# A change to a kernel

A Trainium2 kernel in Tile. Each change is traced through the code before it is run; then its result is given, and at the end why.

## The inputs

From the reference program:

~~~python
kernel_name = 'mk_gnn_preln_d4_gnn_r16_1c521f'
~~~

The reference program's inputs, by name, type and shape:

~~~text
x: float32 [3125, 256]
src: int32 [103125]
dst: int32 [103125]
edge_attr_18: float32 [103125, 18]
edge_attr_64: float32 [103125, 64]
edge_type_8: int32 [103125]
edge_weight: float32 [103125]
L0_gnn_Wqkv: float32 [256, 512]
L0_gnn_bqkv: float32 [512]
L0_gnn_Wk_rpe: float32 [18, 128]
L0_gnn_bk_rpe: float32 [128]
L0_gnn_Wq_rpe: float32 [18, 128]
L0_gnn_bq_rpe: float32 [128]
L1_gnn_Wq: float32 [256, 256]
L1_gnn_bq: float32 [256]
L1_gnn_Wk: float32 [256, 256]
L1_gnn_bk: float32 [256]
L1_gnn_Wv: float32 [256, 256]
L1_gnn_bv: float32 [256]
L1_gnn_We: float32 [64, 32]
L1_gnn_be: float32 [32]
L1_gnn_Wo: float32 [256, 256]
L1_gnn_bo: float32 [256]
L1_gnn_ln1_g: float32 [256]
L1_gnn_ln1_b: float32 [256]
L1_gnn_ln2_g: float32 [256]
L1_gnn_ln2_b: float32 [256]
L1_gnn_W1: float32 [256, 1024]
L1_gnn_b1: float32 [1024]
L1_gnn_W2: float32 [1024, 256]
L1_gnn_b2: float32 [256]
L1_gnn_alpha: float32 [1]
L1_gnn_beta: float32 [1]
L2_gnn_weight: float32 [8, 256, 256]
L2_gnn_gamma: float32 [256]
L2_gnn_beta: float32 [256]
L3_gnn_W: float32 [256, 256]
L3_gnn_attn_l: float32 [4, 64]
L3_gnn_attn_r: float32 [4, 64]
L3_gnn_bias: float32 [256]
~~~

## The kernel

This version passes the check below. Parts that the changes do not touch are left out, as marked.

~~~python
import numpy as np
import concourse.bacc as bacc
import concourse.bass as bass
import concourse.tile as tile
from concourse import mybir
from concourse.bass_utils import run_bass_kernel_spmd
F32 = mybir.dt.float32
F32R = mybir.dt.float32r
BF16 = mybir.dt.bfloat16
I32 = mybir.dt.int32
I16 = mybir.dt.int16
AF = mybir.ActivationFunctionType
OP = mybir.AluOpType
AX = mybir.AxisListType
PSUM = bass.MemoryType.PSUM
DRAM = bass.MemoryType.DRAM
N, E, D = 3125, 103125, 256
NB, B = 125, 25
CT = 34
CAP = 128 * CT
EP = E + CAP
HT = 806
HG = 269
BIG = 1.0e30
EW = 128 * 840
RW = 400
def run(steps):
    while True:
        try:
            next(steps)
        except StopIteration as e:
            return e.value
class Active:
    def __init__(self):
        self.steps = []
    def add(self, steps, first=False):
        self.steps.insert(0 if first else len(self.steps), steps)
    def advance(self):
        for a in list(self.steps):
            if next(a, 0) is not None:
                self.steps.remove(a)
class Gnn:
    def __init__(self, tc, I, O):
        self.tc, self.nc, self.I, self.O = tc, tc.nc, I, O
        self.behind = []
    def pool(self, name, bufs, space=None):
        return (self.tc.tile_pool(name=name, bufs=bufs, space=space) if space
                else self.tc.tile_pool(name=name, bufs=bufs))
    def rstd(self, pool, mv, P=NB, tag=""):
# ... lines 50 to 57 left out
        nc.vector.scalar_tensor_tensor(nm, mv[:, 0:1], -1.0, rs, op0=OP.mult, op1=OP.mult)
        return rs, nm
    def pause(self, n):
        for _ in range(n):
# ... lines 62 to 73 left out
    def transpose(self, pool, ps, x, name, gb=None, tag="tp"):
        nc = self.nc
        p = ps.tile([128, 2, NB], F32, name=tag)
        for k in range(2):
            nc.tensor.transpose(p[:, k], x[:, k * 128:(k + 1) * 128], self.ident[:NB, :NB])
        yield from self.pause(2)
        t = pool.tile([128, 2, NB], F32, name=name)
        if gb is None:
            nc.scalar.copy(t, p)
        else:
            for k in range(2):
                nc.scalar.activation(t[:, k], p[:, k], AF.Identity, scale=gb[:, 0, k:k + 1], bias=gb[:, 1, k:k + 1])
        return t
# ... lines 87 to 91 left out
    def split(self, hilo, x):
        nc = self.nc
        nc.scalar.copy(hilo[:, 0], x)
        nc.vector.tensor_sub(hilo[:, 1], x, hilo[:, 0].bitcast(F32))
    def split3(self, pool, parts, x, scale=1.0):
# ... lines 97 to 101 left out
        nc.vector.scalar_tensor_tensor(r, x, scale, parts[:, 0], op0=OP.mult, op1=OP.subtract)
        yield
        nc.scalar.copy(parts[:, 1], r)
        yield
        yield
        nc.vector.tensor_sub(parts[:, 2], r, parts[:, 1])
    def bcast_row(self, t, src):
        P, n = t.shape
        self.nc.sync.dma_start(t, bass.AP(tensor=src.tensor, offset=src.offset, ap=[[0, P], [1, n]]))
    def columns(self, pool, name, g, b):
        t = pool.tile([128, 2, 2], F32, name=name)
        self.nc.sync.dma_start(t[:, 0], g.rearrange("(k p) -> p k", p=128))
        self.nc.sync.dma_start(t[:, 1], b.rearrange("(k p) -> p k", p=128))
        return t
    def load_w(self, t, w):
        self.nc.sync.dma_start(t, w.rearrange("(k p) n -> p k n", p=128))
    def run(self, upto=4):
        tc, nc = self.tc, self.nc
# ... lines 120 to 128 stand in the diff
            with cmp.Else():
                self.l0_edges()
                self.l0_attend()
                if upto > 1:
                    self.l1()
                if upto > 2:
                    self.l2()
                if upto > 3:
                    self.l3()
                else:
                    self.nc.sync.dma_start(self.O["out"], (self.X1, self.X2, self.X3)[upto - 1])
    def constants(self):
        nc, c = self.nc, self.c
        self.iota_f = c.tile([128, 128], F32, name="iota_f")
        nc.gpsimd.iota(self.iota_f, pattern=[[1, 128]], base=0, channel_multiplier=0,
                       allow_small_or_imprecise_dtypes=True)
        self.iota_p = c.tile([128, 1], F32, name="iota_p")
        nc.gpsimd.iota(self.iota_p, pattern=[[0, 1]], base=0, channel_multiplier=1,
                       allow_small_or_imprecise_dtypes=True)
        self.iota_n = c.tile([128, B + 1], F32, name="iota_n")
        nc.gpsimd.iota(self.iota_n, pattern=[[NB, B + 1]], base=0, channel_multiplier=0,
                       allow_small_or_imprecise_dtypes=True)
        self.ident = c.tile([128, 128], F32, name="ident")
        nc.vector.tensor_scalar(self.ident, self.iota_f, self.iota_p, None, op0=OP.is_equal)
        self.identb = c.tile([128, 128], BF16, name="identb")
        nc.vector.tensor_copy(self.identb, self.ident)
        self.ones = c.tile([128, 128], F32, name="ones")
        nc.vector.memset(self.ones, 1.0)
        self.next = c.tile([128, 1], BF16, name="next")
        nc.vector.tensor_scalar_add(self.next, self.iota_p, 1.0)
        self.mhalf = c.tile([128, 1], F32, name="mhalf")
        nc.vector.memset(self.mhalf, -0.5)
        self.flag = c.tile([1, 1], I32, name="flag")
        self.xn = c.tile([NB, 2, B], F32, name="xn")
        self.rp_dst = c.tile([1, B + 1], I32, name="rp_dst")
        self.rp_src = c.tile([1, B + 1], I32, name="rp_src")
        self.S0 = c.tile([NB, B], F32, name="S0")
        self.mid = c.tile([NB, B], F32, name="mid")
        self.half = c.tile([NB, B], F32, name="half")
    def memory(self):
# ... lines 169 to 171 left out
        self.R = d.tile([EP, RW], F32, name="R")
        self.EAS = d.tile([2, 19, EW], F32, name="EAS")
        self.EPD = d.tile([B, CAP, 32], F32, name="EPD")
# ... lines 175 to 184 left out
        self.DLR = d.tile([B, CT, 128], BF16, name="DLR")
        self.LOR = d.tile([B, CT, 128], BF16, name="LOR")
        sh = [128, B, CT]
        self.srcD = d.tile(sh, I32, name="srcD")
        self.ixD = d.tile(sh, I32, name="ixD")
        self.ewD = d.tile(sh, F32, name="ewD")
        self.dlD = d.tile(sh, F32, name="dlD")
        self.hiD = d.tile(sh, BF16, name="hiD")
        self.loD = d.tile(sh, BF16, name="loD")
        self.badD = d.tile(sh, F32, name="badD")
        self.BD = d.tile([B, 2], I32, name="BD")
        self.BS = d.tile([B, 2], I32, name="BS")
        self.BASE = d.tile([B, 128], F32, name="BASE")
        self.SPAN = d.tile([B, NB, 2], F32, name="SPAN")
        self.FIRST = d.tile([HT + 1, 1], F32, name="FIRST")
    def offset(self, row, b, eng=None):
        eng = eng or self.nc.sync
        if len(self.behind) > 1 and eng is self.nc.sync:
            with self.tc.issue_after(self.behind[-2].ins):
                return eng.value_load(row[0:1, b:b + 1], min_val=0, max_val=E)
        return eng.value_load(row[0:1, b:b + 1], min_val=0, max_val=E)
    def keep(self, pool, src, dt, name):
        t = pool.tile([128, B, CT], dt, name=name)
        self.nc.sync.dma_start(t, src)
        return t
    def prologue(self, a, w, ps):
        tc, nc, I = self.tc, self.nc, self.I
        dg = a.tile([128, HT], I32, name="dg")
        nc.sync.dma_start(dg, I["dst"][:128 * HT].rearrange("(p t) -> p t", p=128))
        sg = a.tile([128, HT], I32, name="sg")
# ... lines 215 to 220 stand in the diff
        nc.vector.tensor_scalar_add(lim, self.iota_n, -0.5)
        for b in range(1, B + 1):
            if b % 2:
                j = w.tile([128, HT], BF16, name="j", bufs=1)
                nc.vector.tensor_scalar(j, dg, float(NB * b), 0.0, op0=OP.is_lt, op1=OP.add,
                                        accum_out=cnt[:, 0, b:b + 1])
            else:
                j = w.tile([128, HT], BF16, name="js", bufs=1)
                nc.scalar.activation(j, dg, AF.Sign, bias=lim[:, b:b + 1], scale=-1.0,
                                     accum_out=cnt[:, 1, b:b + 1])
        ev = cnt[:, :, 2::2]
# ... lines 232 to 295 stand in the diff
        for k, rp, bd in ((1, self.rp_dst, self.BD), (2, self.rp_src, self.BS)):
            cn = a.tile([1, B], F32, name="cn%d" % k)
            nc.vector.tensor_sub(cn, rp[:, 1:], rp[:, :B])
            nc.vector.tensor_scalar(cn, cn, CAP + 0.5, 0.0, op0=OP.is_gt, op1=OP.add,
                                    accum_out=u[:, k:k + 1])
            bi = a.tile([1, B, 2], I32, name="bi%d" % k)
            nc.vector.tensor_scalar(bi[:, :, 0], rp[:, :B], -63.5, 1.0 / 128, op0=OP.add, op1=OP.mult)
            nc.vector.tensor_scalar(bi[:, :, 1], rp[:, 1:], 63.5, 1.0 / 128, op0=OP.add, op1=OP.mult)
            if k == 1:
                nc.vector.tensor_scalar_mul(bi, bi, u[:, 3:4])
                uh = a.tile([1, 1], F32, name="uh")
# ... lines 307 to 315 stand in the diff
        ft = a.tile([3, 269], F32, name="ft")
        nc.gpsimd.iota(ft, pattern=[[128, 269]], base=0, channel_multiplier=269 * 128,
                       allow_small_or_imprecise_dtypes=True)
        nc.sync.dma_start(self.FIRST.rearrange("(p t) o -> p (t o)", p=3), ft)
        sp = a.tile([NB, B, 2], F32, name="sp")
# ... lines 321 to 376 stand in the diff
    def l0_weights(self, pool):
        self.w0 = pool.tile([128, 2, 512], F32, name="w0")
        self.load_w(self.w0, self.I["L0_gnn_Wqkv"])
        self.b0 = pool.tile([1, 512], F32, name="b0")
        self.nc.sync.dma_start(self.b0, self.I["L0_gnn_bqkv"].rearrange("(o n) -> o n", o=1))
    def l0_table(self, w, ps, b, kv2):
        nc = self.nc
        sl = slice(b * NB, (b + 1) * NB)
        x = w.tile([NB, D], F32, name="x")
        nc.sync.dma_start(x, self.I["x"][sl])
        yield from self.pause(4)
        nc.scalar.activation(x, x, AF.Relu, bias=self.xn[:, 1, b:b + 1], scale=self.xn[:, 0, b:b + 1])
        yield from self.pause(2)
        hT = yield from self.transpose(w, ps, x, "hT", tag="ep")
        yield from self.pause(2)
        p = ps.tile([NB, 512], F32, name="ep")
        nc.tensor.matmul(p, lhsT=self.ones[0:1, :NB], rhs=self.b0, start=True, stop=False)
# ... lines 394 to 397 left out
        nc.scalar.copy(kv2[:, 0], p[:, 128:])
# ... lines 399 to 404 left out
    def rows_of(self, pool, rows, b, t0, t1, name, bufs=None):
        r = pool.tile([NB, (t1 - t0) * 128], BF16, name=name, bufs=bufs)
        self.nc.sync.dma_start(r, bass.AP(tensor=rows.tensor, offset=rows.offset + (b * CT + t0) * 128,
                                          ap=[[0, NB], [1, (t1 - t0) * 128]]))
        return r
    def onehot_edges(self, eng, o, ids, t0, t1):
        n = t1 - t0
        eng.tensor_tensor(
            o, ids[:, t0:t1, None].to_broadcast([128, n, NB]),
            self.iota_f[:, None, :NB].to_broadcast([128, n, NB]), op=OP.is_equal)
        return o
    def onehot_act(self, pool, neg, t0, t1, name):
# ... lines 417 to 420 left out
        nc.scalar.activation(o, o, AF.Relu, bias=self.ones[:, 0:1], scale=-1.0)
        return o
    def l0_edges(self):
        tc, nc, I = self.tc, self.nc, self.I
        G = CT // 2
        with (self.pool("e0", 1) as c, self.pool("ew", 2) as w, self.pool("er", 3) as w3,
              self.pool("erow", 9) as rw, self.pool("eps", 2, PSUM) as ps, self.pool("eps1", 1, PSUM) as ps1,
              tc.manual_schedule()):
# ... lines 429 to 438 left out
            eas = [c.tile([128, CAP], F32R, name="eas%d" % i) for i in range(2)]
            for e in eas:
                nc.vector.tensor_copy(e.rearrange("p (a n) -> p a n", n=256),
                                      zr[:, None, :256].to_broadcast([128, 17, 256]))
# ... lines 443 to 449 left out
            nc.vector.tensor_scalar(mask, self.iota_f, self.iota_p, -2.0, op0=OP.is_le, op1=OP.mult)
# ... lines 451 to 453 left out
            lo = self.keep(c, self.loD, BF16, "lo")
            hi = self.keep(c, self.hiD, BF16, "hi")
            bad = self.keep(c, self.badD, F32, "bad")
            kvs, ohls, poss, Xs, hot, ps_, rows, m2s, active = {}, {}, {}, {}, {}, {}, {}, {}, Active()
            done = set()
            def load_ids(b):
                if b < B:
                    ohls[b] = self.rows_of(c, self.LOR, b, 0, CT, "ohl")
            def loads(b):
                v = nc.sync.value_load(self.rp_dst[0:1, b:b + 1], min_val=0, max_val=E)
                for k in range(2):
                    nc.sync.dma_start(eas[b % 2][32 * k:32 * k + 19].bitcast(F32), self.EAS[k][:, bass.ds(v, CAP)])
                    yield from self.pause(4)
            def places(b):
                ohl = ohls[b]
                for i in range(2):
                    h = slice(i * CAP // 2, (i + 1) * CAP // 2)
                    nc.vector.tensor_scalar(ohl[:, h], ohl[:, h], self.iota_p[:NB], None, op0=OP.is_equal)
                    yield
                oh = w.tile([128, B, CT], BF16, name="oh")
                nc.vector.tensor_tensor(oh, hi[:, b, None].to_broadcast([128, B, CT]), nit[:, :B], op=OP.is_equal)
                yield
                m2 = m2s[b] = c.tile([128, 2, CT, B], F32, name="m2")
                active.add(earlier(b, oh))
                ol = c.tile([128, NB, CT], BF16, name="ol")
                for i in range(5):
                    h = slice(i * B, (i + 1) * B)
                    nc.vector.tensor_tensor(ol[:, h], lo[:, b, None].to_broadcast([128, B, CT]), nit[:, h],
# ... lines 482 to 484 left out
                for g in range(2):
                    p = ps1.tile([128, 17, B], F32, name="sm", bufs=2)
                    for u in range(17):
                        t = g * 17 + u
                        nc.tensor.matmul(p[:NB, u], lhsT=ol[:, :, t], rhs=oh[:, :, t], start=True, stop=True)
# ... lines 490 to 492 left out
                    nc.scalar.copy(Xn[:, :, 1 + g * 17:18 + g * 17].rearrange("p h t -> p t h"), p[:NB])
# ... lines 494 to 497 left out
                nc.vector.tensor_tensor_scan(X.rearrange(f), keep[:NB].rearrange(f), Xn.rearrange(f), 0.0,
                                             op0=OP.mult, op1=OP.add)
                yield from self.pause(2)
                Xp = w.tile([NB, 2, B, CT + 1], BF16, name="Xs")
                nc.scalar.copy(Xp[:, 0], X)
# ... lines 503 to 505 left out
                for g in range(2):
                    p = ps1.tile([128, 17, B], F32, name="sm", bufs=2)
# ... lines 508 to 515 left out
                    nc.vector.tensor_mul(m2[:, 1, g * 17:(g + 1) * 17], p,
                                         oh[:, :, g * 17:(g + 1) * 17].rearrange("p h t -> p t h"))
# ... lines 518 to 528 left out
                poss[b] = w.tile([128, CT], I32, name="pos")
                nc.vector.tensor_add(poss[b], rk[:, 0], bad[:, b])
            def earlier(b, oh):
                ohl, m2 = ohls[b], m2s[b]
                last = None
                for t0 in range(0, CT, 4):
# ... lines 535 to 548 left out
                    q = ps1.tile([128, 17, B], F32, name="sm", bufs=2)
                    for i in range(n):
                        nc.tensor.matmul(q[:, i], lhsT=m[:, i], rhs=oh[:, :, t0 + i], start=True, stop=True)
                    last = (m2[:, 0, t0:t0 + n], q[:, :n], oh[:, :, t0:t0 + n].rearrange("p h t -> p t h"))
# ... lines 553 to 556 left out
            def features(b):
                v = nc.sync.value_load(self.rp_dst[0:1, b:b + 1], min_val=0, max_val=E)
                tiles = [(t, min(8, CT - t)) for t in range(0, CT, 8)]
                es = []
                def load(t0, n):
                    es.append(w.tile([65, n * 128], F32, name="e64", bufs=3))
                    nc.sync.dma_start(es[-1], I["ea64"][:, bass.ds(v + t0 * 128, n * 128)])
# ... lines 564 to 566 left out
                for i, (t0, n) in enumerate(tiles):
# ... lines 568 to 576 left out
                    nc.scalar.copy(ep[:, :n], p[:, :n])
                    yield
                    nc.sync.dma_start(self.EPD[b, t0 * 128:(t0 + n) * 128].rearrange("(p t) c -> p t c", p=128), ep[:, :n])
            def onehot(k, part):
                b, g = divmod(k, G)
                if g % 4 == 0:
                    n = min(8, CT - 2 * g) * 128
                    if part == 0:
                        hot[k] = self.rows_of(w3, self.DLR, b, 2 * g, 2 * g + n // 128, "ohr", 4)
# ... lines 586 to 589 left out
            def project(k, u, part):
# ... lines 591 to 594 left out
                if part == 0:
                    for h in range(2):
                        nc.tensor.matmul(p[:, u, 0:256], lhsT=eas[b % 2][:, t::CT], rhs=rp2[:, h], start=h == 0,
# ... lines 598 to 603 left out
            def row(k, part):
                if part == 0:
                    rows[k] = [rw.tile([128, 2, RW], F32, name="row")]
                    nc.scalar.copy(rows[k][0][:, :, 0:384], ps_[k][:, :, 128:512])
                elif part == 1:
                    rows[k].append(w.tile([128, 2, 128], F32, name="qk"))
                    nc.vector.tensor_mul(rows[k][1], ps_.pop(k)[:, :, 0:128], rows[k][0][:, :, 0:128])
                else:
                    nc.vector.reduce_sum(rows[k][0][:, :, 384:400],
                                         rows[k][1].rearrange("p t (h d) -> p t h d", h=16), axis=AX.X)
            def scatter(k, u):
                b, g = divmod(k, G)
                t = 2 * g + u
                i = nc.gpsimd.indirect_dma_start(
                    out=self.R, out_offset=bass.IndirectOffsetOnAxis(ap=poss[b][:, t:t + 1], axis=0),
                    in_=rows[k][0][:, u], in_offset=None, bounds_check=E - 1, oob_is_err=False)
                if k or u:
                    tc.declare_no_dep(i.ins, group="scatter", reason="the rows are distinct")
# ... lines 622 to 625 left out
            while k < K:
# ... lines 627 to 631 left out
                for i in range(3):
# ... lines 633 to 644 left out
                    active.advance()
                k += 1
    def seg_masks(self, w, ps, ids, H):
# ... lines 648 to 656 left out
        nc.scalar.copy(nf, d[:, None, 0:CT].to_broadcast([128, H, CT]))
        nb = w.tile([128, H, CT], F32, name="nb")
        nc.scalar.copy(nb, d[:, None, 1:CT + 1].to_broadcast([128, H, CT]))
        p = ps.tile([H, 2, 128], F32, name="sp")
        nc.tensor.transpose(p[:, 0], ids[:, 0:1].to_broadcast([128, H]), self.ident)
        nc.tensor.transpose(p[:, 1], ids[:, CT - 1:CT].to_broadcast([128, H]), self.ident)
        yield from self.pause(3)
        si = w.tile([H, 128, 2], F32, name="si")
        nc.scalar.copy(si, p.rearrange("h k p -> h p k"))
        si = si.rearrange("h p k -> h (p k)")
# ... lines 667 to 670 left out
        nc.vector.tensor_tensor(et, si[:, 1:], si[:, :-1], op=OP.not_equal)
# ... lines 672 to 674 left out
    def seg_shift(self, w, ps, sc, masks, H):
# ... lines 676 to 691 left out
        nc.tensor.transpose(p[:, 0], G[:, :, 0], self.ident)
        nc.tensor.transpose(p[:, 1], G[:, :, CT - 1], self.ident)
        yield from self.pause(3)
        q = w.tile([H, 128, 2], F32, name="q2")
        nc.scalar.copy(q, p.rearrange("h k p -> h p k"))
# ... lines 697 to 703 left out
        for k in range(2):
            nc.tensor.transpose(r[:, k], g2[:, k], self.ident[:H, :H])
        yield from self.pause(3)
        nc.scalar.copy(G[:, :, 0:CT:CT - 1], r.rearrange("p k h -> p h k"))
# ... lines 708 to 713 left out
    def l0_attend(self):
        tc, nc, I = self.tc, self.nc, self.I
        GS = [(t, min(t + 4, CT)) for t in range(0, CT, 4)]
        OTHER = (4, 8)
        G, K = len(GS), B * len(GS)
        with (self.pool("a1", 1) as a1, self.pool("aw", 2) as w, self.pool("ao", 4) as ohp,
              self.pool("ak", 5) as kp, self.pool("av", 19) as vp, self.pool("as", 1) as sg, self.pool("af", 1) as f,
              self.pool("aq", 3, PSUM) as pq, self.pool("ap", 1, PSUM) as ps, tc.manual_schedule()):
# ... lines 722 to 725 left out
            nc.vector.tensor_scalar_mul(nmid, self.mid, -1.0)
            blocks, ks, vs, hot, qs, ms, masks, active = {}, {}, {}, {}, {}, {}, {}, Active()
            def load(k):
                b, g = divmod(k, G)
                if g == 0:
                    v = nc.sync.value_load(self.rp_src[0:1, b:b + 1], min_val=0, max_val=E)
                    q = w.tile([NB, 3, 128], BF16, name="q", bufs=3)
                    nc.sync.dma_start(q, self.T0q[b * NB:(b + 1) * NB])
                    blocks[b] = [self.R[bass.ds(v, CAP)].rearrange("(p t) c -> p t c", p=128), q]
                win = blocks[b][0][:, GS[g][0]:GS[g][1]]
                n = GS[g][1] - GS[g][0]
                ks[k] = kp.tile([128, n, 128], F32, name="k")
                nc.sync.dma_start(ks[k], win[:, :, 0:128])
                vs[k] = vp.tile([128, n, 272], F32, name="v")
                nc.sync.dma_start(vs[k], win[:, :, 128:RW])
            def onehot(k, part):
# ... lines 742 to 747 left out
                else:
                    oht = w.tile([NB, t1 - t0, 128], BF16, name="oht", bufs=3)
                    nc.vector.tensor_scalar(oht, hot[k], self.half[:, b:b + 1], None, op0=OP.is_le)
                    hot[k] = oht
            def expand(k, u):
                b, g = divmod(k, G)
                t0, t1 = GS[g]
                if u == 0:
                    if g == 0:
                        blocks[b].append(ps.tile([128, CT], F32, name="pi"))
                    qs[k] = pq.tile([128, t1 - t0, 128], F32, name="p")
                if u < t1 - t0:
                    q, pi = blocks[b][1:3]
                    nc.tensor.matmul(pi[:, t0 + u:t0 + u + 1], lhsT=hot[k][:, u], rhs=self.next[:NB],
# ... lines 762 to 764 left out
            def score(k, part):
# ... lines 766 to 768 left out
                if part == 0:
                    ms[k] = w.tile([128, n, 128], F32, name="m")
                    nc.vector.tensor_mul(ms[k], qs.pop(k), ks.pop(k))
# ... lines 772 to 775 left out
                else:
                    if g == 0:
                        blocks[b].append(w.tile([128, 16, CT], F32, name="sc", bufs=3))
                    nc.vector.tensor_add(blocks[b][-1][:, :, t0:t1].rearrange("p h t -> p t h"), ms.pop(k),
                                         vs[k][:, :, 256:272])
            def before(b):
                yield
                pi = blocks[b][2]
                ids = w.tile([128, CT], F32, name="ids", bufs=3)
                nc.vector.tensor_scalar_add(ids, pi, -1.0)
                neg = w.tile([128, CT], F32, name="neg", bufs=3)
                nc.vector.tensor_scalar(neg, pi, -1.0, 1.0, op0=OP.mult, op1=OP.add)
                yield
                m = yield from self.seg_masks(sg, ps, ids, 16)
                masks[b] = m, ids, neg
            def rest(b):
                sc = blocks.pop(b)[-1]
                m, ids, neg = masks.pop(b)
                yield from self.seg_shift(sg, ps, sc, m, 16)
                yield
                ohs, agg, plan = {}, [], {}
                x = f.tile([NB, D], F32, name="x", bufs=3)
                nc.sync.dma_start(x, I["x"][b * NB:(b + 1) * NB])
                def early(g, u):
                    t0, t1 = GS[g]
                    v = vs[b * G + g]
                    if u == 0:
                        nc.scalar.activation(v[:, :, 256:272], sc[:, :, t0:t1].rearrange("p h t -> p t h"), AF.Exp)
                        ohs[g] = ohp.tile([128, t1 - t0, NB], F32, name="oh")
# ... lines 805 to 810 left out
                    if u == 4:
                        nc.scalar.activation(ohs[g], ohs[g], AF.Relu, bias=self.ones[:, 0:1], scale=-1.0)
                def multiply(g):
                    v = vs[b * G + g]
                    vv = v[:, :, 0:256].rearrange("p t (h d) -> p t h d", h=16)
                    nc.gpsimd.tensor_tensor(vv, vv, v[:, :, 256:272, None].to_broadcast(list(vv.shape)), op=OP.mult)
                def add(g, u):
                    t = GS[g][0] + u
                    if t == 0:
                        agg.append(ps.tile([NB, 272], F32, name="agg"))
# ... lines 821 to 823 left out
                for g in range(G):
                    at = 9 * g // 2
                    for u in range(5):
                        plan.setdefault(at + u, []).append((early, g, u))
                    plan[at + 2].append((multiply, g))
                    for u in range(4):
                        plan.setdefault(at + 8 + u, []).append((add, g, u))
# ... lines 831 to 836 left out
            while k < K or active.steps:
# ... lines 838 to 841 left out
                for i in range(5):
# ... lines 843 to 859 left out
                    active.advance()
                for d in (hot, vs):
                    d.pop(k + 2 if d is hot else k - 19, None)
                k += 1
    def l1_weights(self, pool):
        nc, I = self.nc, self.I
# ... lines 866 to 871 left out
    def l0_finish(self, w, ps, agg, sl, x=None):
        nc, I = self.nc, self.I
# ... lines 874 to 882 left out
        nc.vector.tensor_mul(o.rearrange("p (h d) -> p h d", h=16),
                             agg[:, 0:256].rearrange("p (h d) -> p h d", h=16),
                             den[:, :, None].to_broadcast([NB, 16, 16]))
# ... lines 886 to 916 left out
        nc.scalar.copy(q2[:, 0], y)
# ... lines 918 to 920 left out
    def l1(self):
        tc, nc, I = self.tc, self.nc, self.I
# ... lines 923 to 926 left out
        with (self.pool("b1", 1) as a1, self.pool("bw", 2) as w, self.pool("bo", 5) as ohp,
              self.pool("bf", 1) as f, self.pool("bs", 1) as sg,
              self.pool("bq", 3, PSUM) as pq, self.pool("bp", 1, PSUM) as ps, tc.manual_schedule()):
            src = self.keep(a1, self.srcD, I32, "src")
            ring = a1.tile([128, M, L, 264], F32, name="ring")
            flat = ring.rearrange("p m l c -> p m (l c)")
# ... lines 933 to 935 left out
            def load(b):
                ew = w.tile([128, CT], F32, name="ew", bufs=3)
                nc.sync.dma_start(ew, self.ewD[:, b])
                ids = w.tile([128, CT], F32, name="ids", bufs=3)
                nc.sync.dma_start(ids, self.dlD[:, b])
# ... lines 941 to 946 left out
                blocks[b] = ew, ids, q, ep, neg, sc
            def gather(k, u):
                m0, l0 = slot(k)
                b, g = divmod(k, G)
                nc.gpsimd.indirect_dma_start(
                    out=flat[:, m0 + u, l0 * 264:l0 * 264 + 520], out_offset=None, in_=self.T1kv,
# ... lines 953 to 986 left out
            def rest(b):
                ew, ids, _, _, neg, sc = blocks.pop(b)
# ... lines 989 to 999 left out
                def multiply(g):
                    v = vs[g]
                    vv = v[:, :, 0:D].rearrange("p t (h d) -> p t h d", h=8)
                    eng = nc.gpsimd if g % 2 else nc.vector
                    eng.tensor_tensor(vv, vv, v[:, :, D:264, None].to_broadcast([128, 2, 8, 32]), op=OP.mult)
                def add(g):
                    v, oh = vs.pop(g), ohs.pop(g)
# ... lines 1007 to 1053 left out
        nc, I = self.nc, self.I
# ... lines 1055 to 1073 left out
    def l1_finish(self, w, ps, agg, sl, wait=1):
# ... lines 1075 to 1151 left out
    def l2(self):
        tc, nc, I = self.tc, self.nc, self.I
        with (self.pool("c1", 1) as a1, self.pool("cg", 24) as gp, self.pool("coh", 3) as ohp,
              self.pool("cw", 3) as w, self.pool("cp", 2, PSUM) as ps, self.pool("cq", 1, PSUM) as pq):
            ix = self.keep(a1, self.ixD, I32, "ix")
            dl = self.keep(a1, self.dlD, F32, "dl")
            for b in range(B):
                sl = slice(b * NB, (b + 1) * NB)
                agg = ps.tile([NB, D], F32, name="agg")
                for t in range(CT):
                    if t % 17 == 0:
                        oh = ohp.tile([128, 17, NB], F32, name="oh")
# ... lines 1164 to 1174 left out
        nc, I = self.nc, self.I
# ... lines 1176 to 1233 left out
    def l3(self):
        tc, nc, I = self.tc, self.nc, self.I
        with (self.pool("d1", 1) as a1, self.pool("dg", 3) as gp, self.pool("do", 4) as ohp,
              self.pool("dw", 2) as w, self.pool("dp", 2, PSUM) as ps):
            self.l3_weights(a1)
            src = self.keep(a1, self.srcD, I32, "src")
            dl = self.keep(a1, self.dlD, F32, "dl")
            for b in range(B):
# ... lines 1242 to 1263 left out
                for t0 in range(0, CT, 2):
                    oh = ohp.tile([128, 2, NB], F32, name="oh")
# ... lines 1266 to 1287 left out
    def general(self):
        tc, nc, I = self.tc, self.nc, self.I
# ... lines 1290 to 1303 left out
        for H, dv, bounds, tile_, finish, weights in (
# ... lines 1305 to 1308 left out
            with (self.pool("g1", 1) as c, self.pool("gw", 1) as w, self.pool("gf", 1) as f,
# ... lines 1310 to 1314 left out
                with tc.For_i(0, B, 1) as b:
# ... lines 1316 to 1318 left out
                    if H:
                        mx = c.tile([NB, H], F32, name="mx")
                        nc.vector.memset(mx, -BIG)
                        with tc.For_i(t0, t1, 1) as j:
                            sc, _, oh, oht = tile_(w, ps, b, j)
                            self.g_max(w, ps, sc, oht, mx, H)
                    with tc.For_i(t0, t1, 1) as j:
                        if H:
                            sc, msg, oh, oht = tile_(w, ps, b, j)
# ... lines 1328 to 1334 left out
                        else:
                            msg, oh = tile_(w, ps, b, j)
# ... lines 1337 to 1346 left out
    def g_setup(self, c):
# ... lines 1348 to 1354 left out
        si = c.tile([16, 16, NB], F32, name="si")
        nc.gpsimd.iota(si, pattern=[[1, 16], [0, NB]], base=0, channel_multiplier=0,
                       allow_small_or_imprecise_dtypes=True)
# ... lines 1358 to 1383 left out
    def g_onehot(self, w, ps, ids):
        oh = w.tile([128, NB], F32, name="oh")
# ... lines 1386 to 1397 left out
    def g_l0_edges(self, w, ps, b, j, S):
        nc = self.nc
        ids = self.g_ids(w, b, j)
        bad = w.tile([128, 1], F32, name="bad")
        nc.vector.tensor_scalar(bad, ids, 0.0, None, op0=OP.is_lt)
        nc.vector.scalar_tensor_tensor(bad, ids, NB - 0.5, bad, op0=OP.is_gt, op1=OP.add)
        si = self.g_ints(w, 0, j, "si")
        sf = w.tile([128, 1], F32, name="sf")
        nc.vector.tensor_copy(sf, si)
        hi = w.tile([128, 1], I32, name="hi")
# ... lines 1408 to 1412 left out
        nc.vector.scalar_tensor_tensor(lo, bad, 1000.0, lo, op0=OP.mult, op1=OP.add)
        sm = w.tile([128, 1], F32, name="sm")
        nc.vector.scalar_tensor_tensor(sm, bad, 8192.0, sf, op0=OP.mult, op1=OP.add)
# ... lines 1416 to 1433 left out
        ea = w.tile([19, 128], F32, name="ea")
# ... lines 1435 to 1439 left out
        oh, oht = self.g_onehot(w, ps, ids)
# ... lines 1441 to 1450 left out
    def g_l0_tile(self, w, ps, b, j):
# ... lines 1452 to 1465 left out
        oh = w.tile([128, NB], F32, name="oh")
# ... lines 1467 to 1479 left out
    def g_l1_tile(self, w, ps, b, j):
# ... lines 1481 to 1483 left out
        ea = w.tile([65, 128], F32, name="ea")
        nc.sync.dma_start(ea, self.I["ea64"][:, bass.ds(j * 128, 128)])
        ew = w.tile([128, 1], F32, name="ew")
# ... lines 1487 to 1489 left out
        oh, oht = self.g_onehot(w, ps, ids)
# ... lines 1491 to 1501 left out
    def g_l2_tile(self, w, ps, b, j):
        nc = self.nc
        ids = self.g_ids(w, b, j)
        ix = w.tile([128, 1], I32, name="ix")
        nc.vector.scalar_tensor_tensor(ix, self.g_ints(w, 0, j, "si"), 8.0, self.g_ints(w, 2, j, "ri"),
                                       op0=OP.mult, op1=OP.add)
        return self.g_gather(w, self.T2, ix, D, D), self.g_onehot(w, ps, ids)[0]
    def g_l3_tile(self, w, ps, b, j):
# ... lines 1510 to 1512 left out
        oh, oht = self.g_onehot(w, ps, ids)
# ... lines 1514 to 1556 left out
    I = {k: nc.dram_tensor(k, v.shape, mybir.dt.from_np(v.dtype), kind="ExternalInput").ap()
         for k, v in arrays.items()}
# ... lines 1559 to 1562 left out
~~~

## The check

Each version is built for the chip and then run in the instruction-level simulator with its race detector on. The run must end, and the outputs must be finite and agree with the reference within bounds. A version can fail by a data race, a semaphore race, a deadlock, NaN or inf, wrong values, a read of memory that it has not written, or a refusal by the build. The simulator fills memory that was never written with NaN and refuses most reads of bytes that still belong to an earlier tile. Tile gives a tile its slot at its first write; tiles of one tag take their slots in the order in which the code first writes them, while other ready work may be reordered; a deadlock over slots is found when the kernel is built.

## Change 1, to the kernel above

~~~diff
--- before.py
+++ after.py
@@ -120,9 +120,9 @@
         with self.pool("const", 1) as self.c, self.pool("dram", 1, DRAM) as self.d:
             self.constants()
             self.memory()
-            with self.pool("pa", 1) as a, self.pool("pw", 2) as w, self.pool("pps", 1, PSUM) as ps:
+            with (self.pool("pa", 1) as a, self.pool("pw", 2) as w, self.pool("pps", 1, PSUM) as ps,
+                  tc.manual_schedule()):
                 self.prologue(a, w, ps)
-                self.l0_stats(a, w)
             flag = nc.values_load(self.flag[0:1, 0:1], min_val=0, max_val=1)
             with tc.If(flag > 0) as cmp:
                 self.general()
@@ -215,6 +215,10 @@
         nc.scalar.dma_start(sg, I["src"][:128 * HT].rearrange("(p t) -> p t", p=128))
         dn = a.tile([128, HT], I32, name="dn")
         nc.sync.dma_start(dn, I["dst"][1:128 * HT + 1].rearrange("(p t) -> p t", p=128))
+        sides = [self.p_features(a, w), self.l0_stats(a, w)]
+        def advance():
+            for x in sides:
+                next(x, None)
         cnt = a.tile([128, 2, B + 1], F32, name="cnt")
         nc.vector.memset(cnt, 0.0)
         lim = a.tile([128, B + 1], F32, name="lim")
@@ -232,64 +236,100 @@
         nc.vector.tensor_scalar(ev[:, 0], ev[:, 1], 0.5, HT / 2.0, op0=OP.mult, op1=OP.add)
         pr = ps.tile([1, B + 1], F32, name="pr")
         nc.tensor.matmul(pr, lhsT=self.ones[:, 0:1], rhs=cnt[:, 0], start=True, stop=True)
+        hi = a.tile([128, HT], I32, name="hi")
+        nc.vector.tensor_scalar(hi, sg, -62.0, 1.0 / NB, op0=OP.add, op1=OP.mult)
         nc.vector.tensor_copy(self.rp_dst, pr)
         sh = [128, B, CT]
         meta = a.tile([128, B, CT, 3], I32, name="meta")
         ew = a.tile(sh, F32, name="ew")
         for b in range(B):
             eng = nc.sync if b % 2 else nc.scalar
-            win = bass.ds(self.offset(self.rp_dst, b, eng), CAP)
+            win = bass.ds(eng.value_load(self.rp_dst[0:1, b:b + 1], min_val=0, max_val=E), CAP)
             eng.dma_start(meta[:, b], I["meta"][win].rearrange("(p t) k -> p t k", p=128))
             eng.dma_start(ew[:, b], I["ew"][win].rearrange("(p t) -> p t", p=128))
-        flat = "r e -> (r e)"
-        ea = I["ea18"].rearrange(flat).rearrange("(p c) -> p c", p=128)
-        eas = [self.EAS[k].rearrange(flat).rearrange("(p c) -> p c", p=128) for k in range(2)]
-        n = 19 * EW // 128 // 19
-        for j in range(19):
-            x = w.tile([128, n], F32, name="ex")
-            nc.gpsimd.dma_start(x, ea[:, j * n:(j + 1) * n])
-            y = w.tile([128, 2, n], F32R, name="ey")
-            nc.scalar.copy(y[:, 0], x)
-            nc.gpsimd.tensor_tensor(y[:, 1], x, y[:, 0].bitcast(F32), op=OP.subtract)
-            for k in range(2):
-                nc.gpsimd.dma_start(eas[k][:, j * n:(j + 1) * n], y[:, k].bitcast(F32))
-        hi = a.tile([128, HT], I32, name="hi")
-        nc.vector.tensor_scalar(hi, sg, -62.0, 1.0 / NB, op0=OP.add, op1=OP.mult)
+        z = a.tile([128, RW], F32, name="z")
+        nc.gpsimd.memset(z, 0.0)
+        nc.sync.dma_start(self.R[E:E + CAP].rearrange("(p t) c -> p t c", p=128),
+                          z[:, None].to_broadcast([128, CT, RW]))
         lo = a.tile([128, HT], BF16, name="lo")
         nc.vector.scalar_tensor_tensor(lo, hi, -float(NB), sg, op0=OP.mult, op1=OP.add)
         hf = a.tile([128, HT], BF16, name="hf")
         nc.vector.tensor_copy(hf, hi)
-        ph = ps.tile([NB, B], F32, name="ph")
         oh = a.tile([128, B, HT], BF16, name="oh")
         for k in range(B):
             nc.vector.tensor_scalar(oh[:, k], hf, float(k), None, op0=OP.is_equal)
         ol = a.tile([128, NB, HG], BF16, name="ol")
-        for t0 in range(0, HT, HG):
+        ph = ps.tile([B, NB], F32, name="ph")
+        def histogram(t0):
             n = min(HG, HT - t0)
             for k in range(NB):
                 nc.vector.tensor_scalar(ol[:, k, :n], lo[:, t0:t0 + n], float(k), None, op0=OP.is_equal)
+                if k % 8 == 7:
+                    advance()
             for t in range(t0, t0 + n):
-                nc.tensor.matmul(ph, lhsT=ol[:, :, t - t0], rhs=oh[:, :, t], start=t == 0, stop=t == HT - 1)
+                nc.tensor.matmul(ph, lhsT=oh[:, :, t], rhs=ol[:, :, t - t0], start=t == 0, stop=t == HT - 1)
+        histogram(0)
+        src, dst, rel = (meta[:, :, :, k] for k in range(3))
+        dl = a.tile(sh, F32, name="dl")
+        nc.vector.tensor_sub(dl, dst, self.iota_n[:, :B, None].to_broadcast(sh))
+        bad = a.tile(sh, F32, name="bad")
+        b2 = a.tile(sh, F32, name="b2")
+        nc.vector.tensor_scalar(b2, dl, 0.0, None, op0=OP.is_lt)
+        chi = a.tile(sh, I32, name="chi")
+        nc.vector.tensor_scalar(chi, src, -62.0, 1.0 / NB, op0=OP.add, op1=OP.mult)
+        nc.vector.scalar_tensor_tensor(bad, dl, NB - 0.5, b2, op0=OP.is_gt, op1=OP.add)
+        clo = a.tile(sh, F32, name="clo")
+        nc.vector.scalar_tensor_tensor(clo, chi, -float(NB), src, op0=OP.mult, op1=OP.add)
+        chb = a.tile(sh, BF16, name="chb")
+        nc.vector.tensor_copy(chb, chi)
+        nc.vector.scalar_tensor_tensor(clo, bad, 1000.0, clo, op0=OP.mult, op1=OP.add)
+        ix = a.tile(sh, I32, name="ix")
+        nc.vector.scalar_tensor_tensor(ix, src, 8.0, rel, op0=OP.mult, op1=OP.add)
+        clb = a.tile(sh, BF16, name="clb")
+        nc.vector.tensor_copy(clb, clo)
+        nc.vector.tensor_scalar_mul(bad, bad, float(1 << 20))
+        si = a.tile(sh, I32, name="si")
+        nc.gpsimd.tensor_copy(si, src)
+        histogram(HG)
+        for d, t in ((self.loD, clb), (self.hiD, chb), (self.badD, bad), (self.srcD, si), (self.ixD, ix),
+                     (self.ewD, ew), (self.dlD, dl)):
+            nc.sync.dma_start(d, t)
+        rows = [(t, r, b0) for b0 in range(0, B, 4) for t, r in ((clo, self.LOR), (dl, self.DLR))]
+        def more_rows(n):
+            for t, r, b0 in rows[:n]:
+                n = min(4, B - b0)
+                q = w.tile([CT, 4, 128], BF16, name="r")
+                p = ps.tile([CT, 4, 128], F32, name="rows", bufs=2)
+                for i in range(n):
+                    nc.tensor.transpose(p[:, i], t[:, b0 + i], self.ident)
+                nc.scalar.copy(q[:, :n], p[:, :n])
+                nc.sync.dma_start(r[b0:b0 + n].rearrange("b t p -> t b p"), q[:, :n])
+            del rows[:n]
+        more_rows(8)
+        un = a.tile([128, 1], F32, name="un")
+        j = w.tile([128, HT], BF16, name="j", bufs=1)
+        nc.vector.scalar_tensor_tensor(j, dn, 0.0, dg, op0=OP.add, op1=OP.is_lt, accum_out=un)
+        histogram(2 * HG)
+        more_rows(6)
+        HT_ = a.tile([B, NB], F32, name="HT")
+        nc.vector.tensor_copy(HT_, ph)
+        ht = ps.tile([NB, B], F32, name="ht")
+        nc.tensor.transpose(ht, HT_, self.ident[:B, :B])
         H = a.tile([NB, B], F32, name="H")
-        nc.vector.tensor_copy(H, ph)
+        nc.vector.tensor_copy(H, ht)
         above = a.tile([128, 128], F32, name="above")
         nc.vector.tensor_scalar(above, self.iota_f, self.iota_p, None, op0=OP.is_gt)
         pt = ps.tile([NB, 2, B], F32, name="pt")
         nc.tensor.matmul(pt[:, 0], lhsT=above[:NB, :NB], rhs=H, start=True, stop=True)
         nc.tensor.matmul(pt[:, 1], lhsT=self.ones[:NB, :NB], rhs=H, start=True, stop=True)
+        pu = ps.tile([1, B + 1], F32, name="pr")
+        nc.tensor.matmul(pu[:, 0:1], lhsT=self.ones[:, 0:1], rhs=un, start=True, stop=True)
         inc = a.tile([NB, B + 1], F32, name="inc")
         nc.vector.memset(inc[:, 0:1], 0.0)
         nc.vector.tensor_tensor_scan(inc[:, 1:], self.ones[:NB, :B], pt[:, 1], 0.0,
                                      op0=OP.mult, op1=OP.add)
         nc.vector.tensor_add(self.S0, inc[:, :B], pt[:, 0])
         nc.vector.tensor_copy(self.rp_src, inc[0:1])
-        nc.vector.tensor_scalar(self.half, H, 0.5, -0.5, op0=OP.mult, op1=OP.add)
-        nc.vector.tensor_add(self.mid, self.half, pt[:, 0])
-        un = a.tile([128, 1], F32, name="un")
-        j = w.tile([128, HT], BF16, name="j", bufs=1)
-        nc.vector.scalar_tensor_tensor(j, dn, 0.0, dg, op0=OP.add, op1=OP.is_lt, accum_out=un)
-        pu = ps.tile([1, B + 1], F32, name="pr")
-        nc.tensor.matmul(pu[:, 0:1], lhsT=self.ones[:, 0:1], rhs=un, start=True, stop=True)
         u = a.tile([1, 4], F32, name="u")
         nc.vector.tensor_scalar(u[:, 0:1], pu[:, 0:1], 0.5, None, op0=OP.is_gt)
         nc.vector.tensor_scalar(u[:, 3:4], u[:, 0:1], -1.0, 1.0, op0=OP.mult, op1=OP.add)
@@ -307,9 +347,11 @@
                 nc.vector.tensor_scalar_mul(uh, u[:, 0:1], float(HT))
                 nc.vector.tensor_scalar_add(bi[:, :, 1], bi[:, :, 1], uh)
             nc.sync.dma_start(bd.rearrange("(o b) k -> o b k", o=1), bi)
+        nc.vector.tensor_add(u[:, 1:2], u[:, 1:2], u[:, 2:3])
         nc.vector.tensor_add(u[:, 0:1], u[:, 0:1], u[:, 1:2])
-        nc.vector.tensor_add(u[:, 0:1], u[:, 0:1], u[:, 2:3])
         nc.vector.tensor_scalar(self.flag, u[:, 0:1], 0.5, None, op0=OP.is_gt)
+        nc.vector.tensor_scalar(self.half, H, 0.5, -0.5, op0=OP.mult, op1=OP.add)
+        nc.vector.tensor_add(self.mid, self.half, pt[:, 0])
         bt = a.tile([B, 128], F32, name="bt")
         nc.gpsimd.iota(bt, pattern=[[0, 128]], base=0, channel_multiplier=NB, allow_small_or_imprecise_dtypes=True)
         nc.sync.dma_start(self.BASE, bt)
@@ -321,56 +363,44 @@
         nc.vector.tensor_add(sp[:, :, 0], inc[:, :B], self.mid)
         nc.vector.tensor_copy(sp[:, :, 1], self.half)
         nc.sync.dma_start(self.SPAN.rearrange("b p k -> p b k"), sp)
-        z = a.tile([128, RW], F32, name="z")
-        nc.vector.memset(z, 0.0)
-        for t in range(CT):
-            nc.scalar.dma_start(self.R[E + t * 128:E + (t + 1) * 128], z)
-        src, dst, rel = (meta[:, :, :, k] for k in range(3))
-        dl = a.tile(sh, F32, name="dl")
-        nc.vector.tensor_sub(dl, dst, self.iota_n[:, :B, None].to_broadcast(sh))
-        bad = a.tile(sh, F32, name="bad")
-        b2 = a.tile(sh, F32, name="b2")
-        nc.vector.tensor_scalar(b2, dl, 0.0, None, op0=OP.is_lt)
-        nc.vector.scalar_tensor_tensor(bad, dl, NB - 0.5, b2, op0=OP.is_gt, op1=OP.add)
-        chi = a.tile(sh, I32, name="chi")
-        nc.vector.tensor_scalar(chi, src, -62.0, 1.0 / NB, op0=OP.add, op1=OP.mult)
-        chb = a.tile(sh, BF16, name="chb")
-        nc.vector.tensor_copy(chb, chi)
-        clo = a.tile(sh, F32, name="clo")
-        nc.vector.scalar_tensor_tensor(clo, chi, -float(NB), src, op0=OP.mult, op1=OP.add)
-        nc.vector.scalar_tensor_tensor(clo, bad, 1000.0, clo, op0=OP.mult, op1=OP.add)
-        clb = a.tile(sh, BF16, name="clb")
-        nc.vector.tensor_copy(clb, clo)
-        nc.vector.tensor_scalar_mul(bad, bad, float(1 << 20))
-        si = a.tile(sh, I32, name="si")
-        nc.vector.tensor_copy(si, src)
-        ix = a.tile(sh, I32, name="ix")
-        nc.vector.scalar_tensor_tensor(ix, src, 8.0, rel, op0=OP.mult, op1=OP.add)
-        for d, t in ((self.srcD, si), (self.ixD, ix), (self.ewD, ew), (self.dlD, dl), (self.hiD, chb),
-                     (self.loD, clb), (self.badD, bad)):
-            nc.sync.dma_start(d, t)
-        for t, r in ((dl, self.DLR), (clo, self.LOR)):
-            for b0 in range(0, B, 4):
-                n = min(4, B - b0)
-                q = w.tile([CT, 4, 128], BF16, name="r")
-                p = ps.tile([CT, 4, 128], F32, name="pr")
-                for i in range(n):
-                    nc.tensor.transpose(p[:, i], t[:, b0 + i], self.ident)
-                nc.scalar.copy(q[:, :n], p[:, :n])
-                nc.sync.dma_start(r[b0:b0 + n].rearrange("b t p -> t b p"), q[:, :n])
+        for x in sides:
+            run(x)
+    def p_features(self, a, w):
+        nc = self.nc
+        flat = "r e -> (r e)"
+        ea = self.I["ea18"].rearrange(flat).rearrange("(p c) -> p c", p=128)
+        eas = [self.EAS[k].rearrange(flat).rearrange("(p c) -> p c", p=128) for k in range(2)]
+        J = 12
+        n = 19 * EW // 128 // J
+        ys = []
+        for j in range(J + 1):
+            if j < J:
+                ys.append(w.tile([128, 2, n], F32R, name="ey"))
+                nc.gpsimd.dma_start(ys[j][:, 1].bitcast(F32), ea[:, j * n:(j + 1) * n])
+                yield
+            if j:
+                y = ys[j - 1]
+                nc.scalar.copy(y[:, 0], y[:, 1].bitcast(F32))
+                yield
+                nc.gpsimd.tensor_tensor(y[:, 1], y[:, 1].bitcast(F32), y[:, 0].bitcast(F32), op=OP.subtract)
+                for k in range(2):
+                    nc.gpsimd.dma_start(eas[k][:, (j - 1) * n:j * n], y[:, k].bitcast(F32))
+                yield
     def l0_stats(self, a, w):
         nc = self.nc
         m = a.tile([NB, B], F32, name="xm")
         v = a.tile([NB, B], F32, name="xv")
         for b0 in range(0, B, 5):
             x = w.tile([NB, 5, D], F32, name="xs")
-            nc.sync.dma_start(x, self.I["x"][b0 * NB:(b0 + 5) * NB].rearrange("(b p) n -> p b n", p=NB))
+            nc.gpsimd.dma_start(x, self.I["x"][b0 * NB:(b0 + 5) * NB].rearrange("(b p) n -> p b n", p=NB))
+            yield
             for f, k in ((AF.Copy, 0), (AF.Square, 1)):
                 for b in range(5):
                     j = w.tile([NB, D], F32, name="xj")
                     nc.scalar.activation(j, x[:, b], f, scale=(-1.0 / D, 1.0)[k],
                                          bias=m[:, b0 + b:b0 + b + 1] if k else 0.0,
                                          accum_out=(m, v)[k][:, b0 + b:b0 + b + 1])
+                yield
         nc.vector.tensor_scalar(v, v, 1.0 / D, 1e-5, op0=OP.mult, op1=OP.add)
         nc.gpsimd.tensor_tensor(self.xn[:, 0], v, self.mhalf[:NB].to_broadcast([NB, B]), op=OP.pow)
         nc.vector.tensor_mul(self.xn[:, 1], m, self.xn[:, 0])
~~~

### Trace

1. The hunks in order.
- Hunk 1: `prologue` moves under `tc.manual_schedule()`; the separate `l0_stats` call goes.
- Hunk 2: generators `p_features` and `l0_stats` are put in `sides`; `advance()` steps both.
- Hunk 3: `hi` moves up; `offset` becomes a direct `value_load`; the pad of `R` is zeroed by one broadcast DMA; `ph` becomes `[B, NB]` with swapped operands; the histogram is split in three calls; the `dl`/`bad`/`clo` block moves between them; row transposes use PSUM tag "rows" with `bufs=2`; new `HT_` and PSUM `ht`; `pu` moves.
- Hunk 4: the sum into `u[:, 0:1]` is regrouped; `half` and `mid` move below `flag`.
- Hunk 5: the old tail goes; `run(x)` drains `sides`; `p_features` is new (J=12, tag "ey", float32r); `l0_stats` loads on gpsimd and yields.

2. PSUM banks of "pps". Tag "pr" now holds only `[1, 26]` tiles: 1 bank. `ph` is 125×4 = 500 B: 1 bank. "rows" is 4×128×4 = 2048 B, two slots: 2 banks. `ht` is 100 B: 1 bank. `pt` is 200 B: 1 bank. The total is 6 of 8. Can a `start=True` transpose into "rows" clear the bits of the open `ph` group? The Trainium skill, PSUM — Partial Sum Buffer, states that the first matmul clears only the bank holding its output. `ph` has its own tag and so its own bank, and its group from t=0 to t=805 stays intact.

3. Tag "pr" with one slot. `pr` is last read by `tensor_copy(self.rp_dst, pr)`, long before `pu` is written. No cycle forms.

4. SBUF per partition, pool `a`. `dg`, `sg`, `dn`, `hi`: 4×3224 = 12896. `meta` 10200. Seven 4-byte `sh` tiles plus `ew`: `dl`, `bad`, `b2`, `chi`, `clo`, `ix`, `si`, `ew` = 8×3400 = 27200. `chb`, `clb` 3400. `lo`, `hf` 3224. `oh` 25×806×2 = 40300. `ol` 125×269×2 = 67250. `z` 1600. Small tiles about 4100. The sum is about 170200.
Pool `w`: "j", "js" 3224; "ey" 2×1330×4 = 10640, twice 21280; "r" 2048; "xs" 10240; "xj" 2048: 38840. The const pool adds about 2500. The total is near 211500 against about 212992 usable, so bytes are needed.

5. In bytes, each tile rounded up to 32. Large tiles of `a`: 4×3232 = 12928; 10208; 8×3424 = 27392; 2×1728 = 3456; 2×1632 = 3264; 40320; 67264; 1600; sum 166432. Small tiles: `cnt` 224, `lim` 128, `HT_` 512, `H` 128, `above` 512, `inc` 128, `un` 32, `u` 32, `cn`×2 256, `bi`×2 448, `uh` 32, `bt` 512, `ft` 1088, `sp` 224, `xm`/`xv` 256; sum 4512. Pool `w`: 3264 + 21312 + 2048 + 10240 + 2048 = 38912. Const: 512+32+128+512+256+512+96+32+224+256+384 = 2944. Total 212800 against about 212,800: almost nothing remains. Growth over the passing version: old "ex"+"ey" with n=840 took 6720+13440 = 20160, new 21312, plus `HT_` 512, so 1664 B. The fit holds by this count, with no room for any further reserve.

6. Histogram. `histogram(0)`: n=269, t 0..268. `histogram(269)`: t 269..537. `histogram(538)`: n=268, t 538..805, `stop` at 805. `lhsT=oh[:, :, t]` is `[128, 25]`, `rhs=ol[:, :, t-t0]` is `[128, 125]`, and the output `[25, 125]` matches `ph`. The transpose with `ident[:B, :B]` gives `[125, 25]`, so `H` keeps its meaning. The rewrite of `ol` follows the matmul reads of one tile, which the tile's dependencies order.

7. Counting `advance()`. `k % 8 == 7` holds for k = 7..119: 15 per call, 45 in all. `p_features` yields 12 + 24 = 36 times. `l0_stats` yields 3×5 = 15 times; its tail is traced at advance 16, the first of `histogram(HG)`. `run` on a finished generator meets `StopIteration` at once. `mhalf` is written in `constants`, before that tail.

8. Slots of "ey" (`bufs` 2). Trace order: load 0, load 1, copy 0, subtract 0, stores 0, load 2, copy 1, and so on. Load 2 needs slot 0, freed by stores 0, which precede it on the Pool queue. Load 11 follows stores 9 likewise; j=12 only finishes tile 11. J×n = 12×1330 = 15960 = 19×840, so `EAS` is covered in full. For "xs": load at advances 1, 4, 7, 10, 13; load 7 needs the Squares traced at advance 3. On ACT those sit earlier than anything waiting on load 7. The slots release in trace order.

9. The load `dma_start(ys[j][:, 1].bitcast(F32), ea[...])` has fp32 on both sides, so raw fp32 lands without a cast. It writes into a tile declared float32r, read next by `nc.scalar.copy` through `.bitcast(F32)`, not by a matmul. A DMA into a bitcast view of a float32r tile also stands in `loads` (`eas[b % 2][...].bitcast(F32)`). `y[:, 0]` is written by the copy before the subtract reads it. The subtract is in place, element on element, on the same partitions: lo = x − round(x), the old value. On a rule against an fp32 write into such a tile the Trainium skill does not say; the printed operands have matching dtypes.

10. `more_rows`. `rows` has 7×2 = 14 entries; 8 then 6 takes all. Does `n = min(4, B - b0)` spoil `del rows[:n]`? The name `n` is the parameter and is rebound inside the loop. The slice `rows[:8]` is taken once, so the first call handles entries 0..7: b0 = 0, 0, 4, 4, 8, 8, 12, 12. After the loop n = min(4, 13) = 4, and `del rows[:4]` drops only four. Ten remain: b0 = 8, 8, 12, 12, 16, 16, 20, 20, 24, 24.

11. `more_rows(6)` takes b0 = 8, 8, 12, 12, 16, 16. Blocks 8..15 are written twice with the same values, block group 16..19 once. Entries b0 = 20 and 24 are never traced. `LOR[20:25]` and `DLR[20:25]` have no writer among the printed lines; the removed loop was their writer.

12. Following it. `load_ids(20)` calls `rows_of(c, self.LOR, b, 0, CT, "ohl")`, a DMA from DRAM never written, which holds NaN. `places` compares it with `is_equal` against `iota_p`, and `onehot` reads `DLR` the same way. A comparison with NaN gives 0, so the one-hots of blocks 20..24 are zero. Positions `poss[b]` then collapse to wrong rows of `R`, and rows belonging to those edges stay unwritten. `l0_attend` loads `win[:, :, 0:128]` over those rows, and the NaN fill enters `tensor_mul(ms[k], ...)` and the outputs. The lines after the load in `onehot` are partly left out.

13. Remaining places. The `R` pad DMA writes 128×34 = 4352 rows of 400, each once, from a repeated source, which DMA: Bandwidth & Descriptors allows. `u` regrouped gives the same sum. `half` and `mid` still precede `sp`, and `pt` has no later writer. `un` reuses "j" after its earlier users.

14. Weighing. A refusal for space is possible but the count just fits. The missing blocks 20..24 are certain on every schedule. The unwritten DRAM is expected to be copied as NaN fill rather than refused, so the first event should be NaN in the `ohl` tile of block 20, on the way, with NaN from unwritten `R` rows later. A report as a read of unwritten memory ranks second. The forecast is failure by NaN.

Verdict before the run: it produces NaN or inf (chance of passing: 3 in 100).

### Result

The version produced NaN or inf.

~~~text
NonfiniteError: LOR_99 has 544000 nan elements, 100%
~~~

## Trying a fix

Steps 10 and 11 found this. In the message, 544000 = 125 × 34 × 128, one broadcast `rows_of` read of one whole `LOR` block; 100% NaN fits the untraced blocks 20 to 24. The repair must keep `more_rows`'s requested count distinct from its block size.

~~~diff
--- before.py
+++ after.py
@@ -296,6 +296,6 @@
             nc.sync.dma_start(d, t)
         rows = [(t, r, b0) for b0 in range(0, B, 4) for t, r in ((clo, self.LOR), (dl, self.DLR))]
-        def more_rows(n):
-            for t, r, b0 in rows[:n]:
+        def more_rows(count):
+            for t, r, b0 in rows[:count]:
                 n = min(4, B - b0)
                 q = w.tile([CT, 4, 128], BF16, name="r")
@@ -305,5 +305,5 @@
                 nc.scalar.copy(q[:, :n], p[:, :n])
                 nc.sync.dma_start(r[b0:b0 + n].rearrange("b t p -> t b p"), q[:, :n])
-            del rows[:n]
+            del rows[:count]
         more_rows(8)
         un = a.tile([128, 1], F32, name="un")
~~~

The first call now removes eight entries, and the second handles b0 = 16, 16, 20, 20, 24, 24. Each block of `LOR` and `DLR` is written once; b0 = 24 uses one row of the tile. Fourteen row groups are traced as before, with no new tile or space. The build already passed, so the remaining risk is a second fault in code after the failing read, which the first run never reached. Chance of passing: 93 in 100.

The patched version passed the check.

The pass confirms that the whole work list now gets its writers and the check found no second fault behind the failing read; the patched version was not run on a chip. The patch cures the fault and gives up no overlap and no part of the change. The same lines also close the gap in `DLR`, which the message did not name. Moves such as the regrouped sum passed only together with the rest, so the run proves none of them alone.

## Why change 1 failed

The rule comes from the code: every block of `LOR` and `DLR` needs a writer before `rows_of` reads it. In the kernel before the change, a plain loop over `range(0, B, 4)` wrote every block, and its `n` was no parameter and counted nothing but blocks.

A chip would be harmed as well: it would read stale DRAM as the edges' local node ids for five blocks (not run).

The trace in hindsight. Steps 10 and 11 decided it; their counts hold.

Step 5 is false in its const sum: "96+32+224" has a 32 with no printed tile. The 15 printed const tiles give 2912, not 2944, so the total is 212768, not 212800.

Step 12's chain after the load (zero one-hots, unwritten rows of `R`) rested partly on left-out lines and is not borne out by a run: the message stops at the read of `LOR`. Step 14 expected the NaN fill to be copied on and placed the first NaN in the `ohl` tile; the message names `LOR`, the source of that load, so the run stopped at the read itself.

The first run got past the build, which settles the doubts on space and on step 9's bitcast DMA for the builder. The patched version then passed the whole check.

To carry over. When a loop that fills a DRAM tensor is split into batched calls over a work list, run the list bookkeeping by hand, watch for a count parameter rebound inside the loop, and confirm that every block read later gets a writer.
